# A change to a kernel

A Trainium2 kernel in raw Bass. Each change is traced through the code before it is run; then its result is given, and at the end why.

## The inputs

From the reference program:

~~~python
kernel_name = 'mk_gps_d2_gnn_r8_6b84e8'
~~~

The reference program's inputs, by name, type and shape:

~~~text
x: float32 [1250, 768]
src: int32 [20000]
dst: int32 [20000]
L0_gnn_W: float32 [64, 64]
L0_gnn_attn_l: float32 [1, 12, 64]
L0_gnn_attn_r: float32 [1, 12, 64]
L0_gnn_W_res: float32 [64, 64]
L0_mix_w_qkv: float32 [768, 2304]
L0_mix_w_proj: float32 [768, 768]
L0_mix_b_proj: float32 [768]
L0_ffn_router_w: float32 [8, 768]
L0_ffn_router_b: float32 [8]
L0_ffn_expert_w: float32 [8, 768, 768]
L0_ffn_expert_b: float32 [8, 768]
L1_gnn_W1: float32 [768, 768]
L1_gnn_b1: float32 [768]
L1_gnn_W2: float32 [768, 768]
L1_gnn_b2: float32 [768]
L1_mix_w_qkv: float32 [768, 2304]
L1_mix_w_proj: float32 [768, 768]
L1_mix_b_proj: float32 [768]
L1_ffn_Wg: float32 [8, 768]
L1_ffn_bg: float32 [8]
L1_ffn_W1: float32 [8, 768, 384]
L1_ffn_b1: float32 [8, 384]
L1_ffn_W2: float32 [8, 384, 768]
L1_ffn_b2: float32 [8, 768]
~~~

## The kernel

This version passes the check below. Parts that the changes do not touch are left out, as marked.

~~~python
import concourse.bass as bass
from concourse import mybir
F32 = mybir.dt.float32
FR = mybir.dt.float32r
BF16 = mybir.dt.bfloat16
F16 = mybir.dt.float16
I32 = mybir.dt.int32
U32 = mybir.dt.uint32
ALU = mybir.AluOpType
ACT = mybir.ActivationFunctionType
AX = mybir.AxisListType
P = 128
N = 1250
NT, T = 10, 125
C = 768
KC = C // P
E = 20000
ET = E // T
H, D = 12, 64
NP = H // 2
DW = D + 1
AR = 44
RCH = [(0, 313), (313, 313), (626, 312), (938, 312)]
NE = 8
FH = 384
KT = NT * 2
ET_MAX = (2 * N + NE * (P - 1)) // P
ET_MAX += ET_MAX % 2
ETC = ET_MAX + 2
CH = [(0, 418), (418, 416), (834, 416)]
XNB = 3
LN_AT = {L: L * NT for L in range(4)}
PA = 112
XGROUPS = [(0, 2), (2, 6), (6, 10)]
HC = C // 2
LN_EPS = 1e-5
SLOPE = 0.2
TINY = 1e-37
LOWEST = -3e38
ROUND_P = float(3 << 29)
MAGIC = float(3 << 22)
WD = 50
NW = N // WD
KW = WD * NT
WB = 4
SLOTS = 3
TURNS = -(-ET // SLOTS)
TBITS = 1024
ETP = TURNS * SLOTS
WSLOTS = 6
DEN_AT = {3: (1, 3), 7: (5, 7), 9: (9,)}
RSLOTS = 3
DCH = [(0, 4), (4, 4), (8, 2)]
UNITS = [(c, p) for c in range(len(DCH)) for p in range(NP)]
LATE = DCH[-1][0]
LN1_IN = {(c + 1) * NP + 1 + i: DCH[c][0] + i for c in range(len(DCH) - 1) for i in range(DCH[c][1])}
LR_AT = 384
LG_AT = 64
RG = 4
DMAX = 4 * T
QC = [(o, 250) for o in range(0, N, 250)]
YB = {1: 4}
class Jobs:
    def __init__(self):
        self.owner, self.at = [], {}
    def add(self, name, owners):
        self.at[name] = len(self.owner)
        self.owner += owners
    def filled(self, m):
        return sum(o is not None for o in self.owner[:m + 1])
    def emptied(self, who, m):
        return sum(o == who for o in self.owner[:m + 1])
def plan_jobs():
# ... lines 74 to 131 left out
def graph_transformer(nc, xn_d, y_d, x, src, dst, gW, gWT, gWresT, attnT, w0, wp0, bp0, rwT, rb, ewT, eb,
                      W1, b1c, W2, b2, w1, wp1, bp1, fgT, fbg, fW1, fb1, fW2, fb2, out):
    J = plan_jobs()
    cursor = [(nc.sbuf_base + 63) // 32 * 32]
    def sb(name, shape, dt=F32):
        n = 1
        for s in shape[1:]:
            n *= s
        n *= 2 if dt in (BF16, F16) else 4
        t = nc.alloc_sbuf_tensor_at(name, shape, dt, offset=cursor[0])
        cursor[0] += (n + 31) // 32 * 32
        return t[:]
    PS = nc.alloc_psum_tensor("PS", [P, 8, 512], F32)[:]
    X = sb("X", [T, NT, C])
    xt_base = cursor[0]
    XT = sb("XT", [P, KC, N])
    at_base = cursor[0]
    AT = sb("AT", [T, NT, N], FR)
    ident = sb("ident", [P, P])
    ones = sb("ones", [P, P])
    onesr = sb("onesr", [P, P], FR)
    pick = sb("pick", [P, 2])
    stats = sb("stats", [T, NT, 12])
    mv = sb("mv", [T, NT, 2])
    std = sb("std", [T, NT])
    rstd = sb("rstd", [T, NT])
    gt_base = cursor[0]
    U = sb("U", [T, NT, H])
    P2 = sb("P2", [T, NT, H])
    pref = sb("pref", [T, NE])
    pcol = sb("pcol", [P, 1])
    k128 = sb("k128", [T, 32])
    tq = sb("tq", [T, NT])
    io128 = sb("io128", [T, P], BF16)
    before = sb("before", [T, T], BF16)
    onesb = sb("onesb", [T, T], BF16)
    runs = sb("runs", [T, NE, NT])
    tqk = sb("tqk", [T, KT])
    IDXA = sb("IDXA", [T, KT], U32)
    GW = sb("GW", [T, 2, NT])
    RWA = sb("RWA", [P, 2 * KC * NE + P // RG - NE])
    RWS = RWA[:, 0:2 * KC * NE].rearrange("p (n k e) -> p n k e", n=2, k=KC)
    fold = sb("fold", [P, NE])
    RBI = sb("RBI", [T, 2, NE])
    LG = sb("LG", [T, NT, NE])
    DT = sb("DT", [T, NT])
    base = cursor[0]
    top = nc.sbuf_usable_end // 32 * 32
    cursor[0] = top - XNB * C * 4
    XN = sb("XN", [T, XNB, C])
    cursor[0] = top - XNB * C * 4
    ARW = sb("ARW", [AR, N])
    cursor[0] = top - XNB * C * 4
# ... lines 185 to 190 left out
    cursor[0] = top - XNB * C * 4 - 8192
    EI = sb("EI", [80, 4, T], I32)
    EF = sb("EF", [80, 4, T])
    ES = sb("ES", [T, 2, ETP])
    SBL = sb("SBL", [T, ETP])
# ... lines 196 to 200 left out
    assert cursor[0] <= top - XNB * C * 4
    cursor[0] = base
    WS = sb("WS", [P, 2, KC * C])
    small = cursor[0]
    VR = sb("VR", [T, NT, NP, 2, D + 1])
    KVB = sb("KVB", [P, NP, P + 2])
    TK = sb("TK", [T, 2, HC])
    assert cursor[0] <= top - XNB * C * 4 - 8192, cursor[0]
    cursor[0] = small
    QT = sb("QT", [P, KC, N])
    cursor[0] = at_base
    KR = sb("KR", [T, NT, C])
    TQ = sb("TQ", [P, 2, 2, 418])
    BB = sb("BB", [T, C])
    LO = sb("LO", [T, 3, C])
    LD = sb("LD", [T, 2, 2 * 3 * 2])
    assert cursor[0] <= at_base + NT * N * 4
    cursor[0] = base
    RBS1 = sb("RB_1", [T, 2, DMAX])
    cursor[0] = base
    cursor[0] = base + 5024
    OHK = sb("OHK", [T, SLOTS, KW], BF16)
    OHS = sb("OHS", [T, SLOTS, P], BF16)
    zeros = sb("zeros", [T, P], BF16)
    assert cursor[0] <= base + 5024 + 4 * 2 * DMAX * 4
    cursor[0] = rb_base = base + 5024 + 4 * 2 * DMAX * 4 + 2 * DMAX * 4 + 4 * P * 4 + 64
    RBS = [sb("RB_0", [T, 2, DMAX])]
    F = sb("F", [T, NT, H, DW])
    ut_base = cursor[0]
    UT = sb("UT", [P, 2, 2, DMAX])
    LR = {1: sb("LR1", [P, 2, T])}
    assert cursor[0] <= top - XNB * C * 4 - 8192 - 4512, cursor[0]
    cursor[0] = top - XNB * C * 4 - 8192 - 4512
    WBD = sb("WBD", [P, 2 * P])
    attn_sb = sb("attn_sb", [D, 2 * H])
    vv = sb("vv", [P, 2 * H])
    iok = sb("iok", [T, KW], F16)
    gidx = sb("gidx", [80, 2, NW])
    gidx_i = sb("gidx_i", [80, 2, NW], I32)
    tidx = sb("tidx", [80, 2])
    tidx_i = sb("tidx_i", [80, 2], I32)
    mnx = sb("mnx", [80, 2, 2])
    hit = sb("hit", [80, 2, 2, NW])
    rng = sb("rng", [2 * NW, 1])
    span = sb("span", [1, 8, NW])
    table = sb("table", [1, 3, NW], I32)
    assert cursor[0] <= top - XNB * C * 4 - 8192
    cursor[0] = base + 5024
    WRA = sb("WRA", [T, 4, 2, DMAX])
    RBS += [RBS1, sb("RB_2", [T, 2, DMAX])]
    N1 = sb("N1", [T, 4, P])
    RDN = sb("RDN", [T, 4, 2])
    assert cursor[0] <= rb_base, (cursor[0], rb_base)
    cursor[0] = top - XNB * C * 4 - 8192
    WRB = sb("WRB", [T, WSLOTS - 4, 2, DMAX])
    assert cursor[0] <= top - XNB * C * 4
    WR = [WRA[:, i] for i in range(4)] + [WRB[:, i] for i in range(WSLOTS - 4)]
    cursor[0] = small
    RS = sb("RS", [T, 10, NT, NE])
    R1 = sb("R1", [T, 8, NT])
    SEL = sb("SEL", [T, NE, NT], BF16)
    SUMS = sb("SUMS", [T, NE, NT], BF16)
    CG = sb("CG", [T, NE, NT])
    EB4 = sb("EB4", [T, 4, NE])
    POS = sb("POS", [T, NT, 2])
    TB = sb("TB", [T, 2, KT])
    TL = sb("TL", [T, KT])
    OHR = sb("OHR", [T, KT, P], BF16)
    ot_base = cursor[0]
    LR[2] = sb("LR2", [P, 2, T])
    cursor[0] = ot_base
    OT = sb("OT", [T, KT, ETC])
    TV = sb("TV", [T, KT, 2, ETC], BF16)
    TOKF = sb("TOKF", [P, ETC])
    DROW = sb("DROW", [1, N])
    TOK = sb("TOK", [P, ETC])
    XE = sb("XE", [1, ETC, NE])
    XT1 = sb("XT1", [1, 4, ETC])
    TAB = sb("TAB", [1, 3, ETC], I32)
    IDXF = sb("IDXF", [P, 2])
    IDX = sb("IDX", [P, 2], U32)
    eb_base = cursor[0]
    SX = sb("SX", [P, 2], U32)
    GPB = sb("GPB", [T, 3, 2, NT], BF16)
    GR = sb("GR", [T, 2, NT])
    TVG = sb("TVG", [T, KT, 4, ETC], BF16)
    GTE = sb("GTE", [P, ETC])
    SIDX = sb("SIDX", [P, ETC])
    cursor[0] = eb_base
    EBB1 = sb("EBB1", [P, NE, C])
    assert cursor[0] <= top - XNB * C * 4
    cursor[0] = xt_base
    XG = sb("XG", [P, 2, C])
    XGT = sb("XGT", [P, 2, KC, P])
    YS = sb("YS", [P, 2, C])
    assert cursor[0] <= at_base
    cursor[0] = at_base
    BH = sb("BH", [P, NE, FH])
    HR = sb("HR", [P, 2, FH])
    HT = sb("HT", [P, FH // P, P])
    EBB3 = sb("EBB3", [P, NE, C])
    assert cursor[0] <= at_base + NT * N * 4
    cursor[0] = small
    QK = sb("QK", [P, KC, N])
    K2 = sb("K2", [P, 2, 418])
    JK = sb("JK", [P, 2, 418])
# ... lines 307 to 309 left out
    cursor[0] = yg_base
    BB1 = sb("BB1", [T, 2, C])
    assert cursor[0] <= top - XNB * C * 4
    cursor[0] = gt_base
    SQQ = sb("SQQ", [P, 2, KC, len(QC)])
    SQK = sb("SQK", [P, 2, KC, 3])
    S4 = sb("S4", [P, 4, KC])
    SC = sb("SC", [P, 6, KC])
    assert cursor[0] <= gt_base + NT * 2 * H * 4
    EBB = {1: EBB1, 3: EBB3}
    cursor[0] = base + KC * C * 4
    HH = sb("HH", [T, 2, NT, C], FR)
    hf_base = cursor[0]
    assert hf_base >= yg_base + 2 * C * 4
    HF = sb("HF", [T, 2, HC])
    ta_base = cursor[0]
    LR[3] = sb("LR3", [P, 2, T])
    cursor[0] = ta_base
    TA = sb("TA", [P, 2, 418])
    B1C = sb("B1C", [P, KC])
    assert cursor[0] <= top - 5024, cursor[0]
    cursor[0] = hf_base
    DG = sb("DG", [T, NT, T])
    assert cursor[0] <= top - XNB * C * 4
    cursor[0] = top - 5024
    DB = sb("DB", [P, N])
# ... lines 336 to 357 left out
    tn_filled, tn_emptied, lr_filled, lr_emptied, lg_filled, lg_emptied, dg_ready = (sem(s) for s in (
        "tn_filled", "tn_emptied", "lr_filled", "lr_emptied", "lg_filled", "lg_emptied", "dg_ready"))
# ... lines 360 to 379 left out
    def bank(m):
        return PS[:, m % 8, :]
    def xn_stores(L, b):
        return 32 * (len(range(b, NT, XNB)) * (1 if L == 1 else 2))
    block_ctx = nc.Block()
    block = block_ctx.__enter__()
    R_ROWS = -(-H * N // C)
    TRR = [(t, q) for t in range(NT) for q in range(2)]
# ... lines 388 to 393 left out
    def arrived(u):
        return 16 * sum(copies[v] for v in range(u + 1) if slot_of[v] == slot_of[u])
# ... lines 396 to 400 left out
    def _(sp):
        def x_group(g):
            t0, t1 = XGROUPS[g]
            xs = x[t0 * T:t1 * T, :].rearrange("(t p) c -> p t c", p=T)
            sp.dma_start(X[0:PA, t0:t1, :], xs[0:PA]).then_inc(x_in[g], 16)
            sp.dma_start(X[PA:T, t0:t1, :], xs[PA:T]).then_inc(x_in[g], 16)
# ... lines 407 to 421 left out
        def unit_left(u):
            sp.wait_ge(pe_filled, J.filled(used[u]))
        def expert_loads(L, u0, u1):
            sp.wait_ge(tab_ready, 1 if L == 1 else 2)
            for e in range(2, NE + (1 if L == 1 else 0)):
                first = nc.sync.value_load(TAB[0:1, 1, e - 1:e], min_val=0, max_val=ET_MAX)
                sp.wait_ge(y_filled[L], first + 1)
                load(u0 + e)
# ... lines 430 to 446 left out
        for n, (w, b) in enumerate(((rwT, rb), (fgT, fbg))):
            sp.dma_start(RWS[:, n], w.rearrange("(k p) e -> p k e", p=P)).then_inc(small_in, 16)
            sp.dma_start(RBI[:, n], b.partition_broadcast(T)).then_inc(small_in, 16)
        spare = 2 * N // P * P
        sp.dma_start(y_d[spare:, :], x[0:ET_MAX * P - spare, :]).then_inc(y_cleared, 16)
# ... lines 452 to 454 left out
        for u, (c, p) in enumerate(UNITS):
# ... lines 456 to 458 left out
            sp.dma_start(RBS[u % RSLOTS][:, :, 0:nt * T],
                         rows_d[2 * p:2 * p + 2, t0 * T:(t0 + nt) * T].partition_broadcast(T)).then_inc(rb_in[u % RSLOTS], 16)
        sp.wait_ge(fin_dve, len(UNITS))
        load(U_EW)
# ... lines 463 to 493 left out
    def _(pool):
        nc.gpsimd.memset(ident, 0.0).then_inc(pool_step, 1)
        pool.wait_ge(pool_step, 1)
        nc.gpsimd.affine_select(out=ident, in_=ident, compare_op=ALU.not_equal, fill=1.0, base=0,
                                pattern=[[-1, P]], channel_multiplier=1).then_inc(consts, 1)
        nc.gpsimd.iota(pref_i, pattern=[[-1, NE]], base=NE, channel_multiplier=0).then_inc(consts, 1)
        nc.gpsimd.iota(pcol_i, pattern=[[1, 1]], base=0, channel_multiplier=1).then_inc(consts, 1)
        nc.gpsimd.iota(k128_i, pattern=[[P, 32]], base=0, channel_multiplier=0).then_inc(consts, 1)
        nc.gpsimd.iota(tq_i, pattern=[[1, NT]], base=0, channel_multiplier=0).then_inc(consts, 1)
        nc.gpsimd.iota(io128_i, pattern=[[1, P]], base=0, channel_multiplier=0).then_inc(consts, 1)
        nc.gpsimd.iota(gidx_i, pattern=[[WD, 2], [WD, NW]], base=0, channel_multiplier=0).then_inc(consts, 1)
        nc.gpsimd.iota(tidx_i, pattern=[[80, 2]], base=0, channel_multiplier=1).then_inc(consts, 1)
        nc.gpsimd.iota(iok_i, pattern=[[1, KW]], base=0, channel_multiplier=0).then_inc(consts, 1)
        pool.wait_ge(w_ready, 2 * NT * len(UNITS))
        for t in range(NT):
            d = AT[:, t, t * T:(t + 1) * T]
            nc.gpsimd.tensor_tensor(d, d.bitcast(F32), ident[0:T, 0:T], ALU.add).then_inc(loops, 1)
        def gather(L, n, b):
            tok = TOK[:, bass.ds(n, 1)]
            nc.gpsimd.tensor_tensor(IDXF[:, b:b + 1], tok, ones[:, 0:1], ALU.mult)
            pool.drain()
            nc.gpsimd.tensor_copy(IDX[:, b:b + 1], IDXF[:, b:b + 1])
            pool.drain()
            fetch(L, b)
        def fetch(L, b):
            nc.gpsimd.indirect_dma_start(out=XG[:, b, :], out_offset=None, in_=xn_d,
                                         in_offset=bass.IndirectOffsetOnAxis(ap=IDX[:, b:b + 1], axis=0)
                                         ).then_inc(xg_in[L][b], 16)
        def first_gathers(L, k):
            for b in range(XNB):
                pool.wait_ge(xn_out[b], xn_stores(L, b))
            pool.wait_ge(tok_ready, k)
            for a in range(2):
                fetch(L, a)
            pool.wait_ge(tab_ready, k)
# ... lines 529 to 549 left out
        def add_rows(n, a, landed):
            pool.wait_ge(ys_ready, n + 1)
            for b, count in landed:
                pool.wait_ge(ys_out[3][b], count * 16)
            nc.gpsimd.sem_inc(pool_step, 1)
            nc.gpsimd.indirect_dma_start(out=y_d, out_offset=bass.IndirectOffsetOnAxis(ap=SX[:, a:a + 1], axis=0),
                                         in_=YS[:, a, :], in_offset=None, compute_op=ALU.add).then_inc(ys_out[3][a], 16)
        def gather3(k, b):
            pool.wait_ge(idx_ready, k)
            nc.gpsimd.sem_inc(pool_step, 1)
            fetch(3, b)
# ... lines 561 to 587 left out
    def _(pe):
        def begin(m):
            for k in range(m - 8, -1, -1):
                if k % 8 == m % 8 and J.owner[k]:
                    pe.wait_ge(act_emptied if J.owner[k] == "act" else dve_emptied, J.emptied(J.owner[k], k))
                    break
            return bank(m)
        def transpose_tile(L, t, m):
            pe.wait_ge(xn_ready, L * NT + t + 1)
            for b in range(2):
                ps = begin(m + b)
                for k in range(3):
                    last = nc.tensor.transpose(ps[:, k * T:(k + 1) * T],
                                               XN[:, t % XNB, (3 * b + k) * P:(3 * b + k + 1) * P], ident[0:T, 0:T])
                last.then_inc(pe_filled, 1)
        def weights(u):
            pe.wait_ge(w_in[slot_of[u]], arrived(u))
            return W3[slot_of[u]]
        def rows(m0, lhsT, w, t, halves=2, last_inc=None):
            for b in range(halves):
                ps = begin(m0 + b)
                for k in range(KC):
                    last = nc.tensor.matmul(ps[0:T, 0:HC], lhsT[:, k, t * T:(t + 1) * T], w[:, k, b * HC:(b + 1) * HC],
                                            start=(k == 0), stop=(k == KC - 1))
                last.then_inc(pe_filled, 1)
        def columns(m0, w, rhs):
            for q in range(KC):
                for c, (o, n) in enumerate(CH):
                    ps = begin(m0 + 3 * q + c)
                    for k in range(KC):
                        last = nc.tensor.matmul(ps[:, 0:n], w[:, k, q * P:(q + 1) * P], rhs[:, k, o:o + n],
                                                start=(k == 0), stop=(k == KC - 1))
                    last.then_inc(pe_filled, 1)
        pe.wait_ge(consts, 1)
        transpose_tile(0, 0, J.at["lnt0_0"])
        for t in range(NT):
# ... lines 624 to 642 left out
            if t == 2:
                pe.wait_ge(ranged, 2)
                ps = begin(J.at["rng"])
                nc.tensor.transpose(ps[0:1, 0:2 * NW], rng, ident[0:2 * NW, 0:2 * NW]).then_inc(pe_filled, 1)
                pe.wait_ge(gw_in, 48)
                ps = begin(J.at["attn_vec"])
                nc.tensor.matmul(ps[:, 0:2 * H], wide, attn_sb, start=True, stop=True).then_inc(pe_filled, 1)
        pe.wait_ge(vz_ready, 1)
        for b in range(2):
# ... lines 652 to 669 left out
        ps = begin(J.at["att_max"])
        nc.tensor.matmul(ps[:, 0:1], sel44, gmax[:, 4:5], start=True, stop=True).then_inc(pe_filled, 1)
        w = weights(2)
        pe.wait_ge(table_ready, 1)
        turns_of = {}
        for q in range(KC):
# ... lines 676 to 683 left out
            if q == 1:
                pe.wait_ge(arw_ready, 1)
                ps = begin(J.at["att_cols"])
                for k in range(NT):
                    last = nc.tensor.transpose(ps[0:T, k * H:(k + 1) * H], ARW[0:H, k * T:(k + 1) * T], ident[0:H, 0:H])
                last.then_inc(pe_filled, 1)
        pe.wait_ge(dve_emptied, J.emptied("dve", J.at[f"q0_{KC - 1}"] + 2))
        def linear(t):
            for b in range(2):
                ps = begin(J.at[f"lin{t}"] + b)
                for p in range(3):
                    last = nc.tensor.matmul(ps[0:T, p * (P + 2):(p + 1) * (P + 2)], QT[:, 3 * b + p, t * T:(t + 1) * T],
                                            KVB[:, 3 * b + p, :], start=True, stop=True)
                last.then_inc(pe_filled, 1)
        def turned_rows(t):
            for b in range(2):
                ps = begin(J.at[f"lint{t}"] + b)
                pe.wait_ge(lo_ready, 2 * t + b + 1)
                for k in range(3):
                    last = nc.tensor.transpose(ps[:, k * T:(k + 1) * T], LO[:, t % 3, (3 * b + k) * P:(3 * b + k + 1) * P],
                                               ident[0:T, 0:T])
                last.then_inc(pe_filled, 1)
        def projected(t):
            pe.wait_ge(act_emptied, J.emptied("act", J.at[f"lint{t}"] + 1))
            rows(J.at[f"proj0_{t}"], QT, w, t)
# ... lines 709 to 723 left out
        def turn_round(r):
            t, q = TRR[r]
            if r >= 2:
                pe.wait_ge(tr_emptied, r - 1)
            ps = PS[0:T, 6 + r % 2, :]
            for k in range(3):
                last = nc.tensor.matmul(ps[:, k * P:(k + 1) * P], XT[:, 3 * q + k, t * T:(t + 1) * T], WBD[:, 0:P],
                                        start=True, stop=True)
            last.then_inc(tr_filled, 1)
        formed_r = nc.tensor.alloc_register("formed_r")
        nc.tensor.reg_mov(formed_r, 0)
        for w in range(NW):
            ps = PS[:, w % WB, 0:KW]
            def counted(first):
                formed = nc.tensor.snap(formed_r, min_val=0, max_val=2 * SLOTS * TURNS * NW)
                for k in range(SLOTS):
                    pe.wait_ge(oh_ready, formed + 2 * k + 2)
                    nc.tensor.matmul(ps, OHS[:, k, :], OHK[:, k, :], start=(first and k == 0), stop=True,
                                     skip_group_check=True).then_inc(oh_free, 1)
                nc.tensor.reg_alu(formed_r, formed_r, 2 * SLOTS, ALU.add)
            if w < len(TRR):
                turn_round(w)
            if w >= WB:
                pe.wait_ge(at_ready, w - WB + 1)
            counted(True)
            with nc.tensor.Fori(1, turns_of[w]):
                counted(False)
            nc.tensor.matmul(ps[:, 0:16], zeros, zeros[:, 0:16], start=False, stop=True,
                             skip_group_check=True).then_inc(acc_done, 1)
        pe.wait_ge(tr_emptied, len(TRR))
        pe.wait_ge(f_ready, 1)
        def turned_unit(u):
            c, p = UNITS[u]
            t0, nt = DCH[c]
            if u:
                pe.wait_ge(fin_dve, u)
            for i in range(nt):
                t = t0 + i
                nc.tensor.matmul(PS[0:T, 6, i * P:(i + 1) * P], XT[:, p, t * T:(t + 1) * T], WBD[:, P:], start=True, stop=True)
            pe.wait_ge(ut_ready, 2 * u + 2)
            for i in range(nt):
                nc.tensor.matmul(PS[0:T, 5, 2 * i:2 * i + 2], UT[:, u % 2, 1, i * T:(i + 1) * T], pick, start=True, stop=True)
            for i in range(nt):
                last = nc.tensor.transpose(PS[0:T, 4, i * P:(i + 1) * P], UT[:, u % 2, 0, i * T:(i + 1) * T], ident)
            last.then_inc(fin_pe, 1)
        pe.wait_ge(small_in, 64)
        def turned_half(t, b):
            if b == 0:
                pe.wait_ge(xn_ready, LN_AT[1] + t + 1)
                if 0 < t < LATE:
                    pe.wait_ge(lr_emptied, t)
            elif t < LATE:
                pe.wait_ge(tn_emptied, 2 * t + 1)
            ps = PS[:, 7 if t < LATE else 2 * (t - LATE) + b, :]
            for k in range(3):
                last = nc.tensor.transpose(ps[:, k * T:(k + 1) * T],
                                           XN[:, t % XNB, (3 * b + k) * P:(3 * b + k + 1) * P], ident[0:T, 0:T])
            last.then_inc(tn_filled, 1)
        def logit_rows(n, ps, t):
            for k in range(KC):
                g = k % RG
                last = nc.tensor.matmul(ps[g * (P // RG):(g + 1) * (P // RG), :], RWA[:, (n * KC + k) * NE:(n * KC + k) * NE + P // RG],
                                        XT[:, k, t * T:(t + 1) * T], start=(k < RG), stop=(k + RG >= KC),
                                        tile_position=(0, g * (P // RG)))
            return last
        def logit_rows1(t):
            pe.wait_ge(tn_emptied, 2 * t + 2)
            if 0 < t <= LATE:
                pe.wait_ge(lr_emptied, t)
            ps = PS[:, 6, 0:T] if t > LATE else PS[:, 7, LR_AT:LR_AT + T]
            logit_rows(0, ps, t).then_inc(lr_filled, 1)
        def logits1(t):
            pe.wait_ge(lr_emptied, t + 1)
            nc.tensor.matmul(PS[0:T, 4 if t > LATE else 5, LG_AT + t * NE:LG_AT + (t + 1) * NE], LR[1 if t < LATE else 2][:, t % 2, :], fold, start=True,
                             stop=True).then_inc(lg_filled, 1)
        for u, (c, p) in enumerate(UNITS):
            n = DCH[c][1] * T
            for s in range(NT):
                k = u * NT + s
                num, den = PS[:, 2 * (u % 2), 0:n], PS[:, 2 * (u % 2) + 1, 0:n]
                if s == 0 and u >= 2:
                    pe.wait_ge(ut_ready, 2 * (u - 2) + 1)
                pe.wait_ge(w_ready, 2 * k + 2)
                for j in range(2):
                    last = nc.tensor.matmul(num[j * D:(j + 1) * D], F[:, s, 2 * p + j, 0:D], WR[k % WSLOTS][:, j, 0:n],
                                            start=(s == 0), stop=(s == NT - 1), tile_position=(0, j * D))
                if s == NT - 1:
                    last.then_inc(acc_full, 1)
                if s == 3 and u >= 2:
# ... lines 813 to 831 left out
        turned_unit(len(UNITS) - 1)
        for t in range(LATE, NT):
            for b in range(2):
                turned_half(t, b)
        for t in range(LATE, NT):
            logit_rows1(t)
        for t in range(LATE, NT):
            logits1(t)
        pe.wait_ge(lg_emptied, NT)
        def route(L):
            k = 1 if L == 1 else 2
            pe.wait_ge(sel_ready, k)
            ps = begin(J.at[f"rank{L}"])
            n = NT * NE
            nc.tensor.matmul(ps[0:T, 0:n], before, SEL.rearrange("p e t -> p (e t)"), start=True, stop=False)
            nc.tensor.matmul(ps[0:T, 0:n], onesb, SUMS.rearrange("p e t -> p (e t)"), start=False, stop=True)
            nc.tensor.matmul(ps[0:T, n:n + NE], onesb, SUMS[:, :, NT - 1], start=True, stop=True).then_inc(pe_filled, 1)
            ps = begin(J.at[f"tokens{L}"])
            pe.wait_ge(tv_ready, k)
# ... lines 851 to 858 left out
        def turn(L, n, a, wait_in, copied=None):
# ... lines 860 to 868 left out
            for k in range(KC):
                last = nc.tensor.transpose(PS[:, b0 + k // 3, (k % 3) * P:(k % 3 + 1) * P], XG[:, a, k * P:(k + 1) * P], ident)
            last.then_inc(turned_n[L], 1)
        def weights_of(L, n, u0):
            e = nc.tensor.value_load(TAB[0:1, 0, bass.ds(n, 1)], min_val=0, max_val=NE - 1)
            c = copies[u0]
            pe.wait_ge(w_in[0], (e // 2) * (16 * c) + arrived(u0))
            pe.wait_ge(w_in[1], ((e + 1) // 2) * (16 * c) + (arrived(u0 + 1) - 16 * c))
            return e % 2
# ... lines 878 to 881 left out
        def expert0(n, a, free=None):
            slot = weights_of(1, n, U_EW)
            pe.wait_ge(xgt_ready[1], n + 2)
            pe.wait_ge(y_free[1], n + 1 if free is None else free)
            for b in range(2):
                for k in range(KC):
                    last = nc.tensor.matmul(PS[:, 4 + 2 * a + b, 0:HC], XGT[:, a, k, :],
                                            WS[:, bass.ds(slot, 1), k * C + b * HC:k * C + (b + 1) * HC].rearrange("p a b -> p (a b)"),
                                            start=(k == 0), stop=(k == KC - 1))
            last.then_inc(y_filled[1], 1)
# ... lines 892 to 960 left out
        for t in range(NT + 4):
# ... lines 962 to 976 left out
            if t >= 4:
                pe.wait_ge(act_emptied, J.emptied("act", J.at[f"lr3_{t - 4}"]))
                ps = begin(J.at[f"lg3_{t - 4}"])
                nc.tensor.matmul(ps[0:T, 0:NE], LR[3][:, t % 2, :], fold, start=True, stop=True).then_inc(pe_filled, 1)
        route(3)
        pe.wait_ge(tab_ready, 2)
        turns3 = nc.tensor.value_load(TAB[0:1, 2, 0:1], min_val=1, max_val=ET_MAX // 2 - 1)
        over3 = nc.tensor.value_load(TAB[0:1, 2, 1:2], min_val=1, max_val=2)
        FC = FH // P
        def hidden(n, a, copied=None, free=None):
            slot = weights_of(3, n, U_FF)
            pe.wait_ge(xgt_ready[3], n + 2 if copied is None else copied)
            if not isinstance(n, int):
                pe.wait_ge(hid_summed[3], n if free is None else free)
            for k in range(KC):
                last = nc.tensor.matmul(PS[:, 2 + a, 0:FH], XGT[:, a, k, :],
                                        WS[:, bass.ds(slot, 1), k * FH:(k + 1) * FH].rearrange("p a b -> p (a b)"),
                                        start=(k == 0), stop=(k == KC - 1))
            last.then_inc(hid_filled[3], 1)
        def turn_hidden(n, a):
            pe.wait_ge(hid_ready[3], n + 1)
            pe.wait_ge(ht_ready[3], n + 1)
            for k in range(FC):
                last = nc.tensor.transpose(PS[:, 4, k * P:(k + 1) * P], HR[:, a, k * P:(k + 1) * P], ident)
            last.then_inc(ht_filled[3], 1)
        def expert1(n, a):
            e = nc.tensor.value_load(TAB[0:1, 0, bass.ds(n, 1)], min_val=0, max_val=NE - 1)
            slot = e % 2
            pe.wait_ge(ht_ready[3], n + 2)
            pe.wait_ge(y_free[3], n + 1)
            for b in range(2):
                for k in range(FC):
                    o = KC * FH + k * C + b * HC
                    last = nc.tensor.matmul(PS[:, 5 + b, 0:HC], HT[:, k, :],
                                            WS[:, bass.ds(slot, 1), o:o + HC].rearrange("p a b -> p (a b)"),
                                            start=(k == 0), stop=(k == FC - 1))
            last.then_inc(y_filled[3], 1)
# ... lines 1014 to 1037 left out
    def _(act):
        def full(m):
            act.wait_ge(pe_filled, J.filled(m))
            return bank(m)
        def root(L, t):
            act.wait_ge(ln_var, LN_AT[L] + t + 1)
            nc.scalar.activation(std[:, t:t + 1], std[:, t:t + 1], ACT.Sqrt).then_inc(ln_std, 1)
        def turned_tile(L, t):
            for b in range(2):
                ps = full(J.at[f"lnt{L}_{t}"] + b)
                nc.scalar.activation(XT[:, 3 * b:3 * b + 3, t * T:(t + 1) * T],
                                     ps[:, 0:3 * T].rearrange("p (k n) -> p k n", k=3), ACT.Copy).then_inc(act_emptied, 1)
        def lower_exp(tmp, ps, m_sem):
            nc.scalar.activation(tmp, ps, ACT.Relu, scale=-1.0)
            nc.scalar.drain()
            nc.scalar.activation(tmp, tmp, ACT.Exp, scale=-1.0).then_inc(m_sem, 1)
# ... lines 1054 to 1095 left out
        def empty_round(r):
            t, q = TRR[r]
            act.wait_ge(tr_filled, r + 1)
            for k in range(6):
                h = 6 * q + k
                nc.scalar.activation(F[:, t, h, 0:D], PS[0:T, 6 + r % 2, k * D:(k + 1) * D], ACT.Copy, scale=P2[:, t, h:h + 1])
            nc.scalar.drain().then_inc(tr_emptied, 1)
# ... lines 1103 to 1110 left out
        def keep_rows(L, t):
            b = t % XNB
            act.wait_ge(xn_ready, L * NT + t + 1)
            act.dma_start(xn_d[t * T:t * T + PA, :], XN[0:PA, b, :]).then_inc(xn_out[b], 16)
            act.dma_start(xn_d[t * T + PA:(t + 1) * T, :], XN[PA:T, b, :]).then_inc(xn_out[b], 16)
        def empty_half(t, b):
            act.wait_ge(tn_filled, 2 * t + b + 1)
            ps = PS[:, 7 if t < LATE else 2 * (t - LATE) + b, :]
            nc.scalar.activation(XT[:, 3 * b:3 * b + 3, t * T:(t + 1) * T],
                                 ps[:, 0:3 * T].rearrange("p (k n) -> p k n", k=3), ACT.Copy).then_inc(tn_emptied, 1)
        def empty_rows(t):
            act.wait_ge(lr_filled, t + 1)
            ps = PS[:, 6, 0:T] if t > LATE else PS[:, 7, LR_AT:LR_AT + T]
            nc.scalar.activation(LR[1 if t < LATE else 2][:, t % 2, :], ps, ACT.Copy).then_inc(lr_emptied, 1)
        for u, (c, p) in enumerate(UNITS):
            nt = DCH[c][1]
# ... lines 1127 to 1160 left out
        def route(k):
            act.wait_ge(gexp_in, k)
            nc.scalar.activation(RS[:, 1], RS[:, 0], ACT.Exp).then_inc(gexp_out, 1)
            act.wait_ge(gates_ready, k)
            nc.scalar.activation(TV[:, :, 1, :], OT, ACT.Copy, scale=pcol[0:T, :]).then_inc(tv_ready, 1)
        def columns_of(L, n, a, turned=None, used=None):
            act.wait_ge(turned_n[L], n + 2 if turned is None else turned)
            b0 = 2 * a if L == 1 else 0
            if not isinstance(n, int):
                act.wait_ge(y_filled[L] if L == 1 else hid_filled[L], n if used is None else used)
            for b in range(2):
                nc.scalar.activation(XGT[:, a, 3 * b:3 * b + 3, :], PS[:, b0 + b, 0:3 * P].rearrange("p (k n) -> p k n", k=3),
                                     ACT.Copy)
            nc.scalar.drain().then_inc(xgt_ready[L], 1)
        def store(n, a):
            act.wait_ge(y_free[1], n + 3)
            act.dma_start(y_d[bass.ds(n * P, P), :], YS[:, a, :]).then_inc(ys_out[1][a], 16)
# ... lines 1178 to 1196 left out
        def q1_column(c, q):
            o, n = QC[c]
            ps = full(J.at[f"q1a_{c}"] + q if q < 3 else J.at[f"q1b_{c}"] + q - 3)
            nc.scalar.activation(QK[:, q, o:o + n], ps[:, 0:n], ACT.Copy, accum_out=SQQ[:, 0, q, c:c + 1])
            nc.scalar.activation(JK[:, q % 2, 0:n], ps[:, 0:n], ACT.Square, accum_out=SQQ[:, 1, q, c:c + 1])
            nc.scalar.drain().then_inc(act_emptied, 1)
# ... lines 1203 to 1234 left out
        def scaled_rows(name, k):
            for r in range(20):
                t, b = r // 2, r % 2
                ps = full(J.at[name] + r)
                if 20 * k + r >= 2:
                    act.wait_ge(hf_used, 20 * k + r - 1)
                nc.scalar.activation(HF[:, b, :], ps[0:T, 0:HC], ACT.Copy, scale=DT[:, t:t + 1]).then_inc(act_emptied, 1)
                nc.scalar.drain()
                nc.scalar.activation(HH[:, 0, t, b * HC:(b + 1) * HC], HF[:, b, :], ACT.Copy).then_inc(hf_hi, 1)
# ... lines 1244 to 1252 left out
        for t in range(NT + 1):
# ... lines 1254 to 1258 left out
            for n in ([t - 2] if 2 <= t < NT else [NT - 2, NT - 1] if t == NT else []):
                ps = full(J.at[f"lr3_{n}"])
                nc.scalar.activation(LR[3][:, n % 2, :], ps[:, 0:T], ACT.Copy).then_inc(act_emptied, 1)
        route(2)
        act.wait_ge(tab_ready, 2)
# ... lines 1264 to 1268 left out
        def gelu(n, a):
            act.wait_ge(hid_summed[3], n + 2)
            nc.scalar.activation(HR[:, a, :], HR[:, a, :], ACT.Gelu).then_inc(hid_ready[3], 1)
        def hidden_columns(n):
            act.wait_ge(ht_filled[3], n + 2)
            act.wait_ge(y_filled[3], n + 1)
            nc.scalar.activation(HT, PS[:, 4, 0:FH].rearrange("p (k n) -> p k n", k=FH // P), ACT.Copy).then_inc(ht_ready[3], 1)
# ... lines 1276 to 1293 left out
    def _(dve):
        def full(m):
            dve.wait_ge(pe_filled, J.filled(m))
            return bank(m)
        V = nc.vector
# ... lines 1299 to 1307 left out
        V.tensor_copy(tq, tq_i)
        V.tensor_copy(io128, io128_i)
        V.tensor_copy(iok, iok_i)
        V.tensor_copy(gidx, gidx_i)
        V.tensor_copy(tidx, tidx_i)
        V.drain()
        V.tensor_scalar(before, io128[:, 0:T], pcol[0:T, :], None, ALU.is_gt)
        V.drain()
        V.tensor_scalar(before, before, -1.0, None, ALU.add)
        V.tensor_copy(onesb, ones[0:T, 0:T])
        V.memset(runs[:, :, 1:], 1.0)
        V.memset(runs[:, :, 0:1], 0.0)
        for n in range(2):
            V.tensor_copy(tqk[:, n:KT:2], tq)
        V.tensor_copy(onesr, ones)
        V.tensor_tensor(pick, ident[:, 31:64:32], ident[:, 95:128:32], ALU.add)
        for g in range(RG):
            o = g * (P // RG)
            V.tensor_copy(fold[o:o + P // RG, :], ident[o:o + P // RG, o:o + NE])
        V.tensor_copy(sel44[:, 0:H], ident[0:H, 0:H])
        V.tensor_copy(sel44[:, 32:32 + H], ident[0:H, 0:H])
        V.memset(VR[:, :, :, :, D:], 1.0)
        V.memset(KVB, 0.0)
        def half_stats(t, b):
            V.bn_stats(stats[:, t, 6 * b:6 * b + 6], X[:, t, b * HC:(b + 1) * HC])
        def spread_of(L, t):
            for b in range(2):
                half_stats(t, b)
            V.drain()
            V.bn_aggr(mv[:, t, :], stats[:, t, :])
            V.drain()
            V.tensor_scalar(std[:, t:t + 1], mv[:, t, 1:2], LN_EPS, None, ALU.add).then_inc(ln_var, 1)
# ... lines 1340 to 1353 left out
        def x_arrived(t):
            for g, (t0, t1) in enumerate(XGROUPS):
                if t == t0:
                    dve.wait_ge(x_in[g], 32)
# ... lines 1358 to 1361 left out
        for t in range(NT):
# ... lines 1363 to 1369 left out
            if t == 1:
# ... lines 1371 to 1384 left out
                for a in range(2):
                    V.tensor_reduce(mnx[:, 0, a:a + 1], EF[:, 2 + a, :], AX.X, ALU.min)
                    V.tensor_reduce(mnx[:, 1, a:a + 1], EF[:, 2 + a, :], AX.X, ALU.max)
                V.drain()
                for a in range(2):
# ... lines 1390 to 1404 left out
            if t == 2:
                ps = full(J.at["spans"])
                V.tensor_reduce(rng, ps[0:2 * NW, 0:160], AX.X, ALU.max)
                V.drain().then_inc(ranged, 1)
                V.drain().then_inc(dve_emptied, 1)
# ... lines 1410 to 1444 left out
            for b in range(2):
# ... lines 1446 to 1448 left out
                V.scalar_tensor_tensor(out=KR[:, t, b * HC:(b + 1) * HC], in0=ps[0:T, 0:HC], scalar=0.0,
                                       in1=TK[:, n % 2, :], op0=ALU.max, op1=ALU.add).then_inc(dve_emptied, 1)
        for b in range(2):
            ps = full(J.at["att_rows"] + b)
# ... lines 1453 to 1456 left out
            V.drain().then_inc(dve_emptied, 1)
        V.tensor_reduce(gmax[:, 4:5], gmax[:, 0:4], AX.X, ALU.max)
        V.drain().then_inc(gmax_ready, 1)
        for p in range(NP):
# ... lines 1461 to 1469 left out
        V.tensor_scalar(ARW[0:H, :], ARW[0:H, :], gcol[0:H, :], None, ALU.subtract)
        V.tensor_scalar(ARW[32:32 + H, :], ARW[32:32 + H, :], gcol[32:32 + H, :], 0.0, ALU.add, ALU.max)
        V.drain().then_inc(arw_ready, 1)
        window = {}
        for r in range(18):
# ... lines 1475 to 1480 left out
            V.scalar_tensor_tensor(out=QT[:, r // 3, o:o + n], in0=ps[:, 0:n], scalar=0.0, in1=TQ[:, r % 4 // 2, r % 2, 0:n],
                                   op0=ALU.max, op1=ALU.add).then_inc(dve_emptied, 1)
            for w in range(r, NW, 18):
                window[w] = nc.vector.value_load(table[0:1, 2, w:w + 1], min_val=2 * TBITS, max_val=(TURNS + 1) * TBITS - 1)
        V.drain()
        def normal_rows(t):
            for b in range(2):
                ps = full(J.at[f"lin{t}"] + b)[0:T, 0:3 * (P + 2)].rearrange("p (k n) -> p k n", k=3)
                ld = LD[:, t % 2, 6 * b:6 * b + 6].rearrange("p (k r) -> p k r", k=3)
                V.reciprocal(ld, ps[:, :, P:])
                V.drain()
                if b == 0 and t >= 3:
                    dve.wait_ge(pe_filled, J.filled(J.at[f"lint{t - 3}"] + 1))
                V.tensor_tensor(LO[:, t % 3, b * HC:(b + 1) * HC].rearrange("p (k r d) -> p k r d", k=3, r=2),
                                ps[:, :, 0:P].rearrange("p k (r d) -> p k r d", r=2),
                                ld.unsqueeze(3).to_broadcast([T, 3, 2, D]), ALU.mult).then_inc(lo_ready, 1)
                V.drain().then_inc(dve_emptied, 1)
        def add_tile(name, t):
            for b in range(2):
                ps = full(J.at[name] + b)
                xs = X[:, t, b * HC:(b + 1) * HC]
                V.tensor_tensor(xs, ps[0:T, 0:HC], xs, ALU.add).then_inc(dve_emptied, 1)
        def add_rows(name, n=20):
            for r in range(n):
                t, b = r // 2, r % 2
                ps = full(J.at[name] + r)
                xs = X[:, t, b * HC:(b + 1) * HC]
                V.tensor_tensor(xs, ps[0:T, 0:HC], xs, ALU.add).then_inc(dve_emptied, 1)
# ... lines 1509 to 1531 left out
                                          "a window's first tile is at most ETP less the tiles of its turns")
                for k in range(SLOTS):
                    dve.wait_ge(oh_free, done + k + 1)
                    V.tensor_scalar(OHS[:, k, :], io128, ES[:, 0, bass.ds(tile + k, 1)], None,
                                    ALU.is_equal).then_inc(oh_ready, 1)
                    V.tensor_scalar(OHK[:, k, :], iok, ES[:, 1, bass.ds(tile + k, 1)], -float(KW * w), ALU.subtract,
                                    ALU.is_equal).then_inc(oh_ready, 1)
                nc.vector.reg_alu(tile_r, tile_r, SLOTS, ALU.add)
                nc.vector.reg_alu(done_r, done_r, SLOTS, ALU.add)
        dve.wait_ge(at_ready, NW)
        dve.wait_ge(tr_emptied, len(TRR))
        def denominators(u):
            nt = DCH[UNITS[u][0]][1]
            dve.wait_ge(fin_pe, u + 1)
            rdn = RDN[:, 0:nt, :].rearrange("p t j -> p (t j)")
            V.tensor_scalar(rdn, PS[0:T, 5, 0:2 * nt], TINY, None, ALU.max)
            V.drain()
            V.reciprocal(rdn, rdn)
            V.drain().then_inc(rdn_ready, 1)
        def add_unit(u):
            c, p = UNITS[u]
            t0, nt = DCH[c]
            dve.wait_ge(n1_ready, u + 1)
            z = N1[:, 0:nt, :]
            V.tensor_tensor(z, z, PS[0:T, 6, 0:nt * P].rearrange("p (t c) -> p t c", t=nt), ALU.add)
            V.drain()
            xs = X[:, t0:t0 + nt, p * P:(p + 1) * P]
            V.scalar_tensor_tensor(out=xs, in0=z, scalar=0.0, in1=xs, op0=ALU.max, op1=ALU.add).then_inc(fin_dve, 1)
        dve.wait_ge(small_in, 64)
        def bias_logits(t):
            dve.wait_ge(lg_filled, t + 1)
            V.tensor_tensor(LG[:, t, :], PS[0:T, 4 if t > LATE else 5, LG_AT + t * NE:LG_AT + (t + 1) * NE], RBI[:, 0, :],
                            ALU.add).then_inc(lg_emptied, 1)
        for u, (c, p) in enumerate(UNITS):
            t0, nt = DCH[c]
            dve.wait_ge(rb_in[u % RSLOTS], 16 * (u // RSLOTS + 1))
            for s in range(NT):
                k = u * NT + s
                if k >= WSLOTS:
                    uu, ss = divmod(k - WSLOTS, NT)
                    if ss >= NT - 2:
                        dve.wait_ge(acc_full, 2 * uu + 2)
                    else:
                        dve.wait_ge(w_left, (NT // 2 - 1) * uu + ss // 2 + 1)
                for j in range(2):
                    h = 2 * p + j
                    V.scalar_tensor_tensor(out=WR[k % WSLOTS][:, j, 0:nt * T], in0=RBS[u % RSLOTS][:, j, 0:nt * T],
                                           scalar=U[:, s, h:h + 1], in1=AT[:, s, t0 * T:(t0 + nt) * T].bitcast(F32),
                                           op0=ALU.max, op1=ALU.mult).then_inc(w_ready, 1)
                if u in LN1_IN and s == 1:
                    V.drain()
# ... lines 1583 to 1585 left out
                if u == len(UNITS) - 1 and s == 1:
                    for t in range(LATE, NT):
                        half_stats(t, 0)
                if u and s == 6:
# ... lines 1590 to 1596 left out
        V.drain()
        for t in range(LATE, NT):
            half_stats(t, 1)
        V.drain()
        for t in range(LATE, NT):
            V.bn_aggr(mv[:, t, :], stats[:, t, :])
        V.drain()
        for t in range(LATE, NT):
            V.tensor_scalar(std[:, t:t + 1], mv[:, t, 1:2], LN_EPS, None, ALU.add).then_inc(ln_var, 1)
        for t in range(LATE, NT):
            normal(1, t)
        for t in range(LATE, NT):
            bias_logits(t)
        V.drain().then_inc(stage_done, 1)
        def route(L, k, normalised):
# ... lines 1612 to 1616 left out
            def step(ins):
                V.drain()
            V.memset(EB4[:, 3, :], 0.0)
            V.memset(XT1, 0.0)
            left = LG
            for n in range(2):
                step(V.tensor_reduce(r(n), left, AX.X, ALU.max))
                step(V.tensor_tensor(g(3), left, spread(r(n)), ALU.is_equal))
                step(V.tensor_tensor(g(4), g(3), prefb, ALU.mult))
                step(V.tensor_reduce(r(5), g(4), AX.X, ALU.max))
                step(V.tensor_tensor(picks[:, n], prefb, spread(r(5)), ALU.is_equal))
                if n == 0:
                    left = g(7)
                    step(V.scalar_tensor_tensor(out=left, in0=picks[:, 0], scalar=LOWEST, in1=LG, op0=ALU.mult, op1=ALU.add))
            step(V.tensor_tensor(SEL.rearrange("p e t -> p t e"), picks[:, 0], picks[:, 1], ALU.add))
            V.tensor_tensor_scan(out=SUMS.rearrange("p e t -> p (e t)"), data0=runs.rearrange("p e t -> p (e t)"),
                                 data1=SEL.rearrange("p e t -> p (e t)"), initial=0.0, op0=ALU.mult, op1=ALU.add)
            V.drain().then_inc(sel_ready, 1)
            V.tensor_tensor(g(0), LG, spread(r(0)), ALU.subtract)
            V.drain().then_inc(gexp_in, 1)
            ps = full(J.at[f"rank{L}"])
# ... lines 1638 to 1640 left out
            step(V.tensor_reduce(EB4[:, 0, :], CG, AX.X, ALU.add))
            step(V.tensor_scalar(EB4[:, 0, :], EB4[:, 0, :], 1.0, float(P), ALU.max, ALU.mult))
            step(V.tensor_tensor_scan(out=EB4[:, 1, :], data0=EB4[:, 0, :], data1=EB4[:, 3, :], initial=0.0, op0=ALU.add, op1=ALU.add))
            step(V.tensor_tensor(EB4[:, 2, :], EB4[:, 1, :], EB4[:, 0, :], ALU.subtract))
# ... lines 1645 to 1706 left out
        def weighted(t, n):
            q = 2 * t + n
            dve.wait_ge(yg_in[q % YB[1]], 16 * (q // YB[1] + 1))
            V.scalar_tensor_tensor(out=X[:, t, :], in0=YG1[:, q % YB[1], :], scalar=GW[:, n, t:t + 1], in1=X[:, t, :],
                                   op0=ALU.mult, op1=ALU.add).then_inc(yg_used, 1)
# ... lines 1712 to 1753 left out
        V.scalar_tensor_tensor(out=SC[:, 4], in0=SC[:, 2], scalar=float(N), in1=SC[:, 3], op0=ALU.mult, op1=ALU.add)
# ... lines 1755 to 1776 left out
        def low_parts(k):
            for r in range(20):
                t, b = r // 2, r % 2
                dve.wait_ge(hf_hi, 20 * k + r + 1)
                V.tensor_tensor(HH[:, 1, t, b * HC:(b + 1) * HC], HF[:, b, :],
                                HH[:, 0, t, b * HC:(b + 1) * HC].bitcast(F32), ALU.subtract).then_inc(hf_used, 1)
# ... lines 1783 to 1790 left out
        for t in range(NT + 1):
# ... lines 1792 to 1803 left out
            for n in ([t - 4] if 4 <= t < NT else list(range(NT - 4, NT)) if t == NT else []):
                ps = full(J.at[f"lg3_{n}"])
                V.tensor_tensor(LG[:, n, :], ps[0:T, 0:NE], RBI[:, 1, :], ALU.add).then_inc(dve_emptied, 1)
        V.drain()
        route(3, 2, False)
# ... lines 1809 to 1829 left out
        def hidden_bias(n, a, turned=None):
            dve.wait_ge(hid_filled[3], n + 2)
            if not isinstance(n, int) or n > 0:
                dve.wait_ge(ht_filled[3], n if turned is None else turned)
            e = nc.vector.value_load(TAB[0:1, 0, bass.ds(n, 1)], min_val=0, max_val=NE - 1)
            V.tensor_tensor(HR[:, a, :], PS[:, 2 + a, 0:FH], BH[:, bass.ds(e, 1), :].rearrange("p a b -> p (a b)"),
                            ALU.add).then_inc(hid_summed[3], 1)
        def row_index(m, b, turned):
            dve.wait_ge(turned_n[3], turned)
            V.tensor_copy(IDX[:, b:b + 1], TOK[:, bass.ds(m, 1)]).then_inc(idx_ready, 1)
# ... lines 1840 to 1849 left out
        V.scalar_tensor_tensor(out=SIDX, in0=SIDX, scalar=TOKF[:, 0:1], in1=TOK, op0=ALU.mult, op1=ALU.add)
# ... lines 1851 to 1874 left out
def kernel(x, src, dst, L0_gnn_W, L0_gnn_attn_l, L0_gnn_attn_r, L0_gnn_W_res, L0_mix_w_qkv, L0_mix_w_proj,
# ... lines 1876 to 1892 left out
    for name, a in given:
        a = _np.ascontiguousarray(a)
        arrays[f"in_{name}"] = a
        args[name] = nc.dram_tensor(f"in_{name}", a.shape, mybir.dt.from_np(a.dtype), kind="ExternalInput").ap()
    out = nc.dram_tensor("out_x", (N, C), F32, kind="ExternalOutput").ap()
    xn_d = nc.dram_tensor("xn_rows", (N, C), F32).ap()
    y_d = nc.dram_tensor("expert_rows", (ET_MAX * P, C), F32).ap()
# ... lines 1900 to 1903 left out
~~~

## The check

Each version is built for the chip and then run in the instruction-level simulator with its race detector on. The run must end, and the outputs must be finite and agree with the reference within bounds. A version can fail by a data race, a semaphore race, a deadlock, NaN or inf, wrong values, a read of memory that it has not written, or a refusal by the build. The simulator fills memory that was never written with NaN and refuses most reads of bytes that still belong to an earlier tile.

## Change 1, to the kernel above

~~~diff
--- before.py
+++ after.py
@@ -55,7 +55,7 @@
 LATE = DCH[-1][0]
 LN1_IN = {(c + 1) * NP + 1 + i: DCH[c][0] + i for c in range(len(DCH) - 1) for i in range(DCH[c][1])}
 LR_AT = 384
-LG_AT = 64
+LG_AT = 3 * T + 1
 RG = 4
 DMAX = 4 * T
 QC = [(o, 250) for o in range(0, N, 250)]
@@ -150,7 +150,6 @@
     ident = sb("ident", [P, P])
     ones = sb("ones", [P, P])
     onesr = sb("onesr", [P, P], FR)
-    pick = sb("pick", [P, 2])
     stats = sb("stats", [T, NT, 12])
     mv = sb("mv", [T, NT, 2])
     std = sb("std", [T, NT])
@@ -223,7 +222,7 @@
     OHS = sb("OHS", [T, SLOTS, P], BF16)
     zeros = sb("zeros", [T, P], BF16)
     assert cursor[0] <= base + 5024 + 4 * 2 * DMAX * 4
-    cursor[0] = rb_base = base + 5024 + 4 * 2 * DMAX * 4 + 2 * DMAX * 4 + 4 * P * 4 + 64
+    cursor[0] = rb_base = base + 5024 + 4 * 2 * DMAX * 4 + 2 * DMAX * 4 + 4 * P * 4 + 64 + 32
     RBS = [sb("RB_0", [T, 2, DMAX])]
     F = sb("F", [T, NT, H, DW])
     ut_base = cursor[0]
@@ -250,6 +249,7 @@
     RBS += [RBS1, sb("RB_2", [T, 2, DMAX])]
     N1 = sb("N1", [T, 4, P])
     RDN = sb("RDN", [T, 4, 2])
+    RDP = sb("RDP", [T, 4, 2])
     assert cursor[0] <= rb_base, (cursor[0], rb_base)
     cursor[0] = top - XNB * C * 4 - 8192
     WRB = sb("WRB", [T, WSLOTS - 4, 2, DMAX])
@@ -762,7 +762,7 @@
                 nc.tensor.matmul(PS[0:T, 6, i * P:(i + 1) * P], XT[:, p, t * T:(t + 1) * T], WBD[:, P:], start=True, stop=True)
             pe.wait_ge(ut_ready, 2 * u + 2)
             for i in range(nt):
-                nc.tensor.matmul(PS[0:T, 5, 2 * i:2 * i + 2], UT[:, u % 2, 1, i * T:(i + 1) * T], pick, start=True, stop=True)
+                nc.tensor.transpose(PS[0:T, 5, i * P:(i + 1) * P], UT[:, u % 2, 1, i * T:(i + 1) * T], ident)
             for i in range(nt):
                 last = nc.tensor.transpose(PS[0:T, 4, i * P:(i + 1) * P], UT[:, u % 2, 0, i * T:(i + 1) * T], ident)
             last.then_inc(fin_pe, 1)
@@ -794,7 +794,9 @@
             logit_rows(0, ps, t).then_inc(lr_filled, 1)
         def logits1(t):
             pe.wait_ge(lr_emptied, t + 1)
-            nc.tensor.matmul(PS[0:T, 4 if t > LATE else 5, LG_AT + t * NE:LG_AT + (t + 1) * NE], LR[1 if t < LATE else 2][:, t % 2, :], fold, start=True,
+            if 0 < t < LATE:
+                pe.wait_ge(lg_emptied, t)
+            nc.tensor.matmul(PS[0:T, 7 if t < LATE else t - LATE + 4, LG_AT:LG_AT + NE], LR[1 if t < LATE else 2][:, t % 2, :], fold, start=True,
                              stop=True).then_inc(lg_filled, 1)
         for u, (c, p) in enumerate(UNITS):
             n = DCH[c][1] * T
@@ -1320,7 +1322,6 @@
         for n in range(2):
             V.tensor_copy(tqk[:, n:KT:2], tq)
         V.tensor_copy(onesr, ones)
-        V.tensor_tensor(pick, ident[:, 31:64:32], ident[:, 95:128:32], ALU.add)
         for g in range(RG):
             o = g * (P // RG)
             V.tensor_copy(fold[o:o + P // RG, :], ident[o:o + P // RG, o:o + NE])
@@ -1544,7 +1545,10 @@
             nt = DCH[UNITS[u][0]][1]
             dve.wait_ge(fin_pe, u + 1)
             rdn = RDN[:, 0:nt, :].rearrange("p t j -> p (t j)")
-            V.tensor_scalar(rdn, PS[0:T, 5, 0:2 * nt], TINY, None, ALU.max)
+            parts = PS[0:T, 5, 0:nt * P].rearrange("p (t v j c) -> p v t j c", t=nt, v=2, j=2)[:, :, :, :, P // RG - 1]
+            V.tensor_scalar(RDP[:, 0:nt, :], parts[:, 0], TINY, None, ALU.max)
+            V.drain()
+            V.tensor_tensor(RDN[:, 0:nt, :], parts[:, 1], RDP[:, 0:nt, :], ALU.add)
             V.drain()
             V.reciprocal(rdn, rdn)
             V.drain().then_inc(rdn_ready, 1)
@@ -1560,7 +1564,7 @@
         dve.wait_ge(small_in, 64)
         def bias_logits(t):
             dve.wait_ge(lg_filled, t + 1)
-            V.tensor_tensor(LG[:, t, :], PS[0:T, 4 if t > LATE else 5, LG_AT + t * NE:LG_AT + (t + 1) * NE], RBI[:, 0, :],
+            V.tensor_tensor(LG[:, t, :], PS[0:T, 7 if t < LATE else t - LATE + 4, LG_AT:LG_AT + NE], RBI[:, 0, :],
                             ALU.add).then_inc(lg_emptied, 1)
         for u, (c, p) in enumerate(UNITS):
             t0, nt = DCH[c]
~~~

### Trace

Step 1. The hunks in order.
- `LG_AT` goes from 64 to `3 * T + 1` = 376, the column where logits sit in a PSUM bank.
- `pick` (8 bytes, 32 allocated) is removed, so everything from `stats` up to `base` moves down 32 bytes.
- `rb_base` gains 32 bytes over `base`; `RB_0`, `F`, `UT` and `LR1` follow it.
- `RDP` `[T, 4, 2]` is new, after `RDN`.
- `turned_unit` writes bank 5 with `nt` transposes of `UT[:, u % 2, 1]` in place of two-column matmuls with `pick`.
- `logits1` and `bias_logits` use bank 7 for t < 8, bank 4 for t = 8 and bank 5 for t = 9, at columns 376 to 383; `logits1` gains a wait on `lg_emptied`.
- The line that forms `pick` on VectorE goes.
- `denominators` reads partial sums from bank 5, adds them through `RDP`, then takes the reciprocal.

Step 2. Space. DMAX = 500. From `base + 5024`: `WRA` 16000, `RB_2` 4000, `N1` 2048, `RDN` 32, `RDP` 32, ending at base + 27136. `rb_base` is base + 5024 + 16000 + 4000 + 2048 + 64 + 32 = base + 27168. The assert `cursor[0] <= rb_base` holds with 32 bytes over. In absolute terms `base` falls by 32 and `rb_base` rises by 32 over it, so `F`, `UT` and `LR1` keep their addresses; regions based on `base` end 32 bytes lower against fixed `top` limits.

Step 3. Does the 32-byte relative shift create an overlap? `F` is base + 31168 to 62368, `UT` to 70368, `LR1` to 71368. `LR2`, at `ot_base`, is base + 36864 + 9728 = base + 46592, deep inside `F` before and after. It is filled only for t >= LATE: `turned_unit(len(UNITS) - 1)` comes first, and its `fin_pe` leads through `denominators`, `add_unit` and the late `xn_ready` to `turned_half` and `logit_rows1`. By then every read of `F` is complete. `RB_1` takes 4000 of the 5024 bytes at `base`. No printed neighbour lands on a new boundary.

Step 4. Are the selected values the same? The old column j of `pick` was `ident[:, 31:64:32]` plus `ident[:, 95:128:32]`: for j = 0 rows 31 and 95, for j = 1 rows 63 and 127. After the transpose, the PSUM column within a tile is the `UT` partition. `(t v j c)` with v = 2, j = 2 leaves c = 32, and index `P // RG - 1` = 31 picks column 64v + 32j + 31: 31, 63 for v = 0 and 95, 127 for v = 1. `parts[:, 0]` plus `parts[:, 1]` pairs 31 with 95 and 63 with 127, as before.

Step 5. Is max-then-add equal to add-then-max? The lines forming the denominator rows are left out; if both partials are non-negative sums of exponential weights, max(a, 1e-37) + b differs from max(a + b, 1e-37) by at most 1e-37, and both-zero still gives TINY. Their use as softmax denominators fits that. Could unselected `UT` rows carry NaN? The old matmul contracted over all 128 partitions, so a NaN there would already have poisoned it through 0 * NaN. The set of rows read has not grown.

Step 6. Operand legality. The transpose is fp32 in and out, `[P, T]` to `[T, P]`, with `ident` `[P, P]`, the same shape as the bank 4 line below. For nt = 4 it fills columns 0 to 511: exactly 2 KiB. `tensor_scalar` reads one PSUM tensor `[T, nt, 2]` and writes `RDP[:, 0:nt, :]` of equal shape. `tensor_tensor` has one PSUM and one SBUF input; the Trainium skill's PSUM page allows a VectorE instruction at most one PSUM tensor input, so that holds. Both start at partition 0.

Step 7. Order inside `denominators`. `RDP` is written, `V.drain()`, then read; `RDN` is written, `V.drain()`, then inverted; the final drain carries `rdn_ready`. Bank 5 is read after `fin_pe >= u + 1`, which the last bank 4 transpose raises; the TensorE page states that matmuls complete in program order, so bank 5 is complete too. Bank 5 is rewritten by `turned_unit(u + 1)` only after `fin_dve >= u + 1`, raised by `add_unit(u)`, which needs `n1_ready` and hence `rdn_ready` of that unit. Closed by that chain.

Step 8. Do bank 5 transposes destroy logits? Previously logits sat in bank 5 at columns 64 and up; a full-width write would have overwritten them. They now leave bank 5 for t < 8. In bank 7 `turned_half` takes columns 0 to 374, the logits 376 to 383, and `logit_rows` 384 to 508. No columns overlap.

Step 9. Accumulation bits. `logit_rows` accumulates for k = 4, 5 onto groups 0 and 1. Does a `start=True` into bank 7 fall between? `logits1(t)` waits `lr_emptied >= t + 1`, after `logit_rows1(t)`, and TensorE issues it as a whole after that group. The data of other columns is not cleared by bits. Fine.

Step 10. The new sharing: VectorE now reads bank 7 in `bias_logits(t)`. What keeps `turned_half(t + 1, 0)` on TensorE, and `empty_half(t + 1, 0)` on ScalarE, off the bank at that time? The added `pe.wait_ge(lg_emptied, t)` in `logits1` guards the eight columns only, after the later tile's transposes have gone. `turned_half(t + 1, 0)` waits `xn_ready >= 10 + t + 2` and `lr_emptied >= t + 1`. The second does not cover the VectorE read. The first covers it if `bias_logits(t)` precedes `normal(1, t + 1)` on VectorE. There is another edge: each unit step on TensorE waits `w_ready >= 2 * k + 2`, so anything VectorE did before that step's products is complete. `LN1_IN` puts tiles 0 to 3 in units 7 to 10 and 4 to 7 in units 13 to 16, a whole unit of ten steps per tile. The call sites (two gaps in the unit loops) are left out, so the order is not certain from print.

Step 11. Could the new wait deadlock? `logits1(1)` waits `lg_emptied >= 1`, raised by `bias_logits(0)`, which needs `lg_filled >= 1` from `logits1(0)`, a unit earlier on TensorE. VectorE must reach that call without products freed after `logits1(1)`; with six slots and ten steps between tiles nothing printed closes a cycle. For t = 7 the count is 7, from seven earlier reads.

Step 12. The tail. `bias_logits(7)` has to sit inside the unit loop, since the printed tail covers only 8 and 9, so it precedes `normal(1, 8)`; `logit_rows1(8)` into bank 7 follows `tn_emptied >= 18`, hence `xn_ready` of tile 8. `logits1(8)` writes bank 4, last read by ScalarE before `n1_ready` of unit 17, and `logits1(9)` writes bank 5, last read by `denominators(17)`; both precede the late `xn_ready`. `bias_logits(8)` reads bank 4 while TensorE writes bank 5: different banks.

Step 13. Removed `pick`: its only printed reader was the replaced matmul. No wait went with it.

Step 14. Weighing. Arithmetic, space, operands and the bank 5 chain all close. The riskiest new access is the `bias_logits` read of bank 7 beside the next tile's transposes; the closing lines most likely are `pe.wait_ge(w_ready, 2 * k + 2)` and the `xn_ready` wait in `turned_half`, with the call sites unseen. The forecast is a pass, with a bank conflict as the leading alternative.

Verdict before the run: it passes the check (chance of passing: 71 in 100).

### Result

The version failed with a data race.

~~~text
PsumBankConflict: PSUM bank conflict (core 0): DVE READ(PS) and the earlier PE WRITE(PS) both use PSUM bank 7, partitions 0-31, and nothing orders them: the earlier instruction is PE instruction #1555 and engine DVE is only synchronized with PE instructions through #1548.
Prior Instruction I-3780 :  PE Matmult out=[dt.float32@PS_set+3834:[[4096, 128], [1, 125]]] in=[dt.float32@ident_52_set:[[128, 125], [1, 125]], dt.float32@XN_77_set+1024:[[2304, 125], [1, 128]]] start_tensor_calc=True stop_tensor_calc=True is_transpose=True tile_size=(128, 128) tile_position=(0, 0)  update:S[tn_filled]++1
Current Instruction I-12331 : DVE TensorTensor wait:S[lg_filled]>=1 out=[dt.float32@LG_75_set:[[80, 125], [1, 8]]] in=[dt.float32@PS_set+3960:[[4096, 125], [1, 8]], dt.float32@RBI_74_set:[[16, 125], [1, 8]]] op=AluOpType.add  update:S[lg_emptied]++1
~~~

## Trying a fix

Step 10 found this: PS_set+3960 is bank 7, column 376, read by `bias_logits(0)` after `lg_filled` 1. PE #1555 writes PS_set+3834, column 250, from XN_77_set+1024: `turned_half(1, 0)`. The `lg_emptied` wait must move there, ahead of the later tile's transposes.

~~~diff
--- before.py
+++ after.py
@@ -773,4 +773,5 @@
                 if 0 < t < LATE:
                     pe.wait_ge(lr_emptied, t)
+                    pe.wait_ge(lg_emptied, t)
             elif t < LATE:
                 pe.wait_ge(tn_emptied, 2 * t + 1)
@@ -795,6 +796,4 @@
         def logits1(t):
             pe.wait_ge(lr_emptied, t + 1)
-            if 0 < t < LATE:
-                pe.wait_ge(lg_emptied, t)
             nc.tensor.matmul(PS[0:T, 7 if t < LATE else t - LATE + 4, LG_AT:LG_AT + NE], LR[1 if t < LATE else 2][:, t % 2, :], fold, start=True,
                              stop=True).then_inc(lg_filled, 1)
~~~

`turned_half(t, 0)` now starts after `bias_logits(t - 1)` has read bank 7, and the same tile's `logits1` inherits that order. The new risk is a deadlock. For t = 1 the message speaks against it: at its read DVE depended on PE only through #1548, before the three transposes ending at #1555. Tiles 2 to 7 likely repeat that placement, though the call sites are left out. A hidden fault in the new bank 5 path is a smaller risk. Chance of passing: 87 in 100.

The patched version passed the check.

The run confirms the order and that the moved wait does not deadlock, left-out call sites included; nothing was run on a chip. The patch cures the fault. The kept `lr_emptied` wait is now redundant, since `logits1(t - 1)` already waited for that count. The removal in `logits1` was not tested alone. "Tiles 2 to 7 likely repeat that placement" is a guess at left-out lines.

## Why change 1 failed

The columns are disjoint, but the rule, from the message and the Trainium skill's PSUM page, is per bank and quadrant. Before the change `bias_logits` used bank 5 for these tiles, so `lr_emptied`, which marks ScalarE's copy, sufficed in bank 7. On a chip, overlap in time would raise `PSUM_COLLISION` and could corrupt the read; no chip run is shown (not run).

The trace in hindsight. Step 10 raised this very access, then left it open, and step 14 let it pass with "the closing lines most likely are `pe.wait_ge(w_ready, 2 * k + 2)` and the `xn_ready` wait". `w_ready` orders only VectorE work issued before those products; it says nothing of a read issued later. `xn_ready` would help only if `bias_logits(0)` preceded `normal(1, 1)`, an unproved condition that the message refutes. The sole per-tile wait on the reader's own semaphore stood after the transposes, as step 10 itself noted. Step 11's wait did no harm where it stood; the patched version moves it.

Step 3 also misadds: `POS` and `TL` are padded from 80 to 96 bytes each, so `ot_base` is base + 36864 + 9760 = base + 46624, still inside `F`.

To carry over. When a result moves into a PSUM bank that another engine refills, check that the refill's first write to a bank and quadrant that the result uses is ordered after the last read, by a wait on the reader's own semaphore or by a chain of waits that is known to start after that read. Disjoint columns, or a wait placed after that first write, do not give this order.
